# A change to a kernel

A Trainium2 kernel in Tile for eight cores. Each change is traced through the code before it is run; then its result is given, and at the end why.

## The inputs

From the reference program:

~~~python
kernel_name = 'mk_recurrent_d1_jaxref_r4_e6720c'
~~~

The reference program's inputs, by name, type and shape, before any split over the cores:

~~~text
L0_attn_x: bfloat16 [1, 2048, 512]
L0_attn_W_DQ: bfloat16 [128, 512]
L0_attn_W_UQ: bfloat16 [2048, 128]
L0_attn_W_QR: bfloat16 [1024, 128]
L0_attn_W_DKV: bfloat16 [128, 512]
L0_attn_W_UK: bfloat16 [2048, 128]
L0_attn_W_UV: bfloat16 [2048, 128]
L0_attn_W_KR: bfloat16 [64, 512]
L0_attn_W_O: bfloat16 [512, 2048]
L0_ffn_weight: bfloat16 [512, 512]
L0_ffn_lora_A: bfloat16 [8, 16, 512]
L0_ffn_lora_B: bfloat16 [8, 512, 16]
L0_ffn_router_w: bfloat16 [8, 512]
~~~

## The kernel

This version passes the check below. Lines that stand in the diff are not repeated here, as marked.

~~~python
import math
import ml_dtypes
import numpy as np
import concourse.bass as bass
import concourse.tile as tile
from concourse import mybir
BF = mybir.dt.bfloat16
# ... lines 8 to 15 stand in the diff
SCALE = 1.0 / math.sqrt(192.0)
CLIP = 80.0
HI = math.exp(CLIP * SCALE)
LO = math.exp(-CLIP * SCALE)
# ... lines 20 to 27 stand in the diff
    ident = np.eye(128)
    p = np.zeros((64, 64))
    prot = np.zeros((64, 64))
    for j in range(32):
        p[2 * j, j] = 1
        p[2 * j + 1, 32 + j] = 1
        prot[2 * j + 1, j] = -1
        prot[2 * j, 32 + j] = 1
    perm2 = np.zeros((128, 256))
    for b in range(2):
        perm2[64 * b : 64 * b + 64, 64 * b : 64 * b + 64] = p
# ... lines 39 to 125 stand in the diff
        for b in range(2):
# ... lines 127 to 253 stand in the diff
            for k in range(4):
# ... lines 255 to 458 stand in the diff
~~~

## The check

Each version is built for the chip and then run in the instruction-level simulator with its race detector on. The run must end, and the outputs must be finite and agree with the reference within bounds. A version can fail by a data race, a semaphore race, a deadlock, NaN or inf, wrong values, a read of memory that it has not written, or a refusal by the build. The simulator fills memory that was never written with NaN and refuses most reads of bytes that still belong to an earlier tile. Tile gives a tile its slot at its first write; tiles of one tag take their slots in the order in which the code first writes them, while other ready work may be reordered; a deadlock over slots is found when the kernel is built.

## Change 1, to the kernel above

~~~diff
--- before.py
+++ after.py
@@ -8,8 +8,8 @@
 F32 = mybir.dt.float32
 ALU = mybir.AluOpType
 ACT = mybir.ActivationFunctionType
+ENG = mybir.EngineType
 GROUP = [list(range(8))]
-S_LEN = 2048
 D = 512
 H = 16
 NQ = 256
@@ -20,8 +20,12 @@
 def input_shard_spec():
     eight = ("core_a", "core_b", "hbm")
     return {
+        "L0_attn_W_UQ": (eight, None),
+        "L0_attn_W_UK": (eight, None),
+        "L0_attn_W_QR": (eight, None),
         "L0_attn_W_UV": (eight, None),
         "L0_attn_W_O": (None, eight),
+        "L0_ffn_weight": (eight, None),
     }
 def _consts():
     bf = ml_dtypes.bfloat16
@@ -39,87 +43,147 @@
         perm2[64 * b : 64 * b + 64, 128 + 64 * b : 128 + 64 * b + 64] = prot
     permk = np.zeros((128, 256))
     permk[:64] = np.concatenate([p, p, prot, prot], axis=1)
-    cb = np.concatenate([ident, perm2, permk, np.ones((128, 128))], axis=1).astype(bf)
+    cb = np.concatenate([ident, perm2, permk], axis=1).astype(bf)
     inv = 10000.0 ** (-np.arange(0, 64, 2, dtype=np.float32) / 64)
     f = inv[np.arange(128) % 32]
-    cf = np.zeros((8, 128, 512), np.float32)
+    cfk = np.zeros((8, 128, 512), np.float32)
+    cfq = np.zeros((8, 128, 512), np.float32)
     cm = np.zeros((8, 128, 16), np.float32)
-    part = np.arange(128)
-    kr, kl = part // 16, part % 16
     for r in range(8):
-        ang = (8 * np.arange(NQ) + r).astype(np.float32)[None, :] * f[:, None]
-        cf[r, :, :256] = np.cos(ang)
-        cf[r, :, 256:] = np.sin(ang)
-        cm[r] = (8 * np.arange(16)[None, :] + r) >= (8 * kl + kr)[:, None]
-    return cb, cf, cm.astype(bf)
+        for tab, pos in ((cfk, 256 * r + np.arange(NQ)), (cfq, 8 * np.arange(NQ) + r)):
+            ang = pos.astype(np.float32)[None, :] * f[:, None]
+            tab[r, :, :256] = np.cos(ang)
+            tab[r, :, 256:] = np.sin(ang)
+        cm[r] = (8 * np.arange(16)[None, :] + r) >= np.arange(128)[:, None]
+    return cb, cfk, cfq.astype(bf), cm.astype(bf)
 def kernel(tc: tile.TileContext, ins: dict, outs: list) -> None:
     nc = tc.nc
     out = outs[0]
     a = {k.replace("L0_", ""): v[:] for k, v in ins.items()}
-    cb_np, cf_np, cm_np = _consts()
+    cb_np, cfk_np, cfq_np, cm_np = _consts()
     cb_d = nc.inline_tensor(cb_np, name="cbt")
-    cf_d = nc.inline_tensor(cf_np, name="cft")
+    cfk_d = nc.inline_tensor(cfk_np, name="cfkt")
+    cfq_d = nc.inline_tensor(cfq_np, name="cfqt")
     cm_d = nc.inline_tensor(cm_np, name="cmt")
-    pid_s = nc.sync.partition_id()
-    pid_a = nc.scalar.partition_id()
+    pid = nc.sync.partition_id()
     with (
         tc.sbuf_pool(name="w", bufs=1) as w,
         tc.sbuf_pool(name="work", bufs=2) as wk,
         tc.psum_pool(name="ps", bufs=2) as ps,
     ):
-        xt = w.tile([128, 2, D], BF, name="xt")
-        xv = a["attn_x"][0].rearrange("(b p r) d -> r p b d", b=2, r=8)
-        nc.sync.dma_start(out=xt[:], in_=xv[bass.ds(pid_s, 1)][0])
-        cb = w.tile([128, 768], BF, name="cb")
-        nc.scalar.dma_start(out=cb[:], in_=cb_d[:])
-        ident = cb[:, 0:128]
-        perm2 = cb[:, 128:384]
-        permk = cb[0:64, 384:640]
-        ones = cb[:, 640:768]
-        wdkv = w.tile([128, D], BF, name="wdkv")
-        nc.sync.dma_start(out=wdkv[:], in_=a["attn_W_DKV"])
-        wkr = w.tile([64, D], BF, name="wkr")
-        nc.sync.dma_start(out=wkr[:], in_=a["attn_W_KR"])
-        cf = w.tile([128, 512], F32, name="cf")
-        nc.scalar.dma_start(out=cf[:], in_=cf_d[bass.ds(pid_a, 1)][0])
-        wdq = w.tile([128, D], BF, name="wdq")
-        nc.scalar.dma_start(out=wdq[:], in_=a["attn_W_DQ"])
-        cm = w.tile([128, 16], BF, name="cm")
-        nc.scalar.dma_start(out=cm[:], in_=cm_d[bass.ds(pid_a, 1)][0])
-        wuq = w.tile([128, H, 128], BF, name="wuq")
-        nc.sync.dma_start(out=wuq[:], in_=a["attn_W_UQ"].rearrange("(h p) c -> p h c", p=128))
-        wuk = w.tile([128, H, 128], BF, name="wuk")
-        nc.sync.dma_start(out=wuk[:], in_=a["attn_W_UK"].rearrange("(h p) c -> p h c", p=128))
-        wqr = w.tile([128, 8, 128], BF, name="wqr")
-        nc.scalar.dma_start(out=wqr[:], in_=a["attn_W_QR"].rearrange("(t p) c -> p t c", p=128))
-        wuv = w.tile([128, 2, 128], BF, name="wuv")
-        nc.sync.dma_start(out=wuv[:], in_=a["attn_W_UV"].rearrange("(h p) c -> p h c", p=128))
-        wo = w.tile([128, 4, 256], BF, name="wo")
-        nc.sync.dma_start(out=wo[:], in_=a["attn_W_O"].rearrange("(t p) c -> p t c", p=128))
-        wf = w.tile([128, 4, D], BF, name="wf")
-        nc.scalar.dma_start(out=wf[:], in_=a["ffn_weight"].rearrange("(t p) c -> p t c", p=128))
-        la = w.tile([128, D], BF, name="la")
-        nc.scalar.dma_start(out=la[:], in_=a["ffn_lora_A"].rearrange("e r d -> (e r) d"))
-        lb = w.tile([128, 4, 8, 16], BF, name="lb")
-        for k in range(4):
-            nc.sync.dma_start(
-                out=lb[:, k],
-                in_=a["ffn_lora_B"][:, 128 * k : 128 * k + 128, :].rearrange("e p r -> p e r"),
-            )
-        rw = w.tile([8, D], BF, name="rw")
-        nc.scalar.dma_start(out=rw[:], in_=a["ffn_router_w"])
-        def big(dt=F32, name="S"):
-            return ps.tile([128, 2, 512 if dt == F32 else 1024], dt, tag="S", name=name)
-        def misc(dt=F32, name="M"):
-            return ps.tile([128, 512 if dt == F32 else 1024], dt, tag="M", name=name)
-        xn = w.tile([128, 2, D], BF, name="xn")
-        st = w.tile([128, 2, 6], F32, name="st")
-        mv = w.tile([128, 2, 2], F32, name="mv")
-        rs = w.tile([128, 2], F32, name="rs")
-        eps = w.tile([128, 1], F32, name="eps")
-        nc.vector.memset(eps[:], 1e-5)
+        wall = w.tile([128, 8, 512], BF, name="wall")
+        kc = w.tile([128, 8, NQ], BF, name="kc")
+        kr = w.tile([128, 8, NQ], BF, name="kr")
+        cn = w.tile([128, 8, NQ], BF, name="cn")
+        wfall = w.tile([128, 8, 4, 64], BF, name="wfall")
+        bm = w.tile([128, 8, 2, D], BF, name="bm")
+        yall = [w.tile([128, 8, 256], BF, name=f"yall{c}") for c in range(4)]
+        with (
+            tc.collective(
+                replica_groups=GROUP,
+                shared_outs=[t[:] for t in (wall, kc, kr, cn, wfall, bm, *yall)],
+                sems=10,
+            ) as cc,
+            tc.manual_schedule(engines={ENG.PE, ENG.Activation, ENG.DVE, ENG.Pool, ENG.SP}),
+        ):
+            sems = iter(cc.sems)
+            body(tc, nc, cc, sems, a, out, w, wk, ps, pid,
+                 (cb_d, cfk_d, cfq_d, cm_d), (wall, kc, kr, cn, wfall, bm, yall))
+def body(tc, nc, cc, sems, a, out, w, wk, ps, pid, consts, shared):
+    cb_d, cfk_d, cfq_d, cm_d = consts
+    wall, kc, kr, cn, wfall, bm, yall = shared
+    def send(dst, src, pattern):
+        sem = next(sems)
+        inc = cc.remote_dma_broadcast_einops(dst, src, remote_sem=sem, repeat=pattern)
+        return lambda: cc.wait_inc(sem, inc, acquire=[dst])
+    nc.scalar.preload_act_table_set("natural_log_exp_and_others")
+    cb = w.tile([128, 640], BF, name="cb")
+    nc.scalar.dma_start(out=cb[:], in_=cb_d[:])
+    ident = cb[:, 0:128]
+    perm2 = cb[:, 128:384]
+    permk = cb[0:64, 384:640]
+    wdkv = w.tile([128, D], BF, name="wdkv")
+    nc.sync.dma_start(out=wdkv[:], in_=a["attn_W_DKV"])
+    wkr = w.tile([64, D], BF, name="wkr")
+    nc.sync.dma_start(out=wkr[:], in_=a["attn_W_KR"])
+    wuq = w.tile([128, 2, 128], BF, name="wuq")
+    nc.scalar.dma_start(out=wuq[:], in_=a["attn_W_UQ"].rearrange("(h p) c -> p h c", p=128))
+    wuk = w.tile([128, 2, 128], BF, name="wuk")
+    nc.scalar.dma_start(out=wuk[:], in_=a["attn_W_UK"].rearrange("(h p) c -> p h c", p=128))
+    wqr = w.tile([128, 128], BF, name="wqr")
+    nc.scalar.dma_start(out=wqr[:], in_=a["attn_W_QR"])
+    xk = w.tile([128, 2, D], BF, name="xk")
+    xkv = a["attn_x"][0].rearrange("(r b p) d -> r b p d", b=2, r=8)
+    for b in range(2):
+        nc.sync.dma_start(out=xk[:, b, :], in_=xkv[bass.ds(pid, 1), b][0])
+    cfk = w.tile([128, 512], F32, name="cfk")
+    nc.sync.dma_start(out=cfk[:], in_=cfk_d[bass.ds(pid, 1)][0])
+    xq = w.tile([128, 2, D], BF, name="xq")
+    xqv = a["attn_x"][0].rearrange("(b p r) d -> r p b d", b=2, r=8)
+    nc.sync.dma_start(out=xq[:], in_=xqv[bass.ds(pid, 1)][0])
+    wdq = w.tile([128, D], BF, name="wdq")
+    nc.sync.dma_start(out=wdq[:], in_=a["attn_W_DQ"])
+    cfq = w.tile([128, 512], BF, name="cfq")
+    nc.sync.dma_start(out=cfq[:], in_=cfq_d[bass.ds(pid, 1)][0])
+    cm = w.tile([128, 16], BF, name="cm")
+    nc.sync.dma_start(out=cm[:], in_=cm_d[bass.ds(pid, 1)][0])
+    wf = w.tile([64, D], BF, name="wf")
+    nc.sync.dma_start(out=wf[:], in_=a["ffn_weight"])
+    wuv = w.tile([128, 2, 128], BF, name="wuv")
+    nc.sync.dma_start(out=wuv[:], in_=a["attn_W_UV"].rearrange("(h p) c -> p h c", p=128))
+    wo = w.tile([128, 4, 256], BF, name="wo")
+    nc.sync.dma_start(out=wo[:], in_=a["attn_W_O"].rearrange("(t p) c -> p t c", p=128))
+    la = w.tile([128, D], BF, name="la")
+    nc.sync.dma_start(out=la[:], in_=a["ffn_lora_A"].rearrange("e r d -> (e r) d"))
+    rw = w.tile([8, D], BF, name="rw")
+    nc.sync.dma_start(out=rw[:], in_=a["ffn_router_w"])
+    lb = w.tile([128, 4, 8, 16], BF, name="lb")
+    for k in range(4):
+        nc.sync.dma_start(
+            out=lb[:, k],
+            in_=a["ffn_lora_B"][:, 128 * k : 128 * k + 128, :].rearrange("e p r -> p e r"),
+        )
+    xe = w.tile([128, 4, 256], BF, name="xe")
+    xev = a["attn_x"][0].rearrange("(c q r) (h e) -> r h q c e", c=4, r=8, h=2)
+    for h in range(2):
+        nc.sync.dma_start(out=xe[64 * h : 64 * h + 64], in_=xev[bass.ds(pid, 1), h][0])
+    ones = w.tile([128, 128], BF, name="ones")
+    nc.gpsimd.memset(ones[:], 1.0)
+    eps = w.tile([128, 1], F32, name="eps")
+    nc.vector.memset(eps[:], 1e-5)
+    def big(dt=F32, name="S"):
+        return ps.tile([128, 2, 512 if dt == F32 else 1024], dt, tag="S", name=name)
+    def misc(dt=F32, name="M"):
+        return ps.tile([128, 512 if dt == F32 else 1024], dt, tag="M", name=name)
+    flat = lambda t: t.rearrange("p a b -> p (a b)")
+    wdkvT = w.tile([128, 4, 128], BF, name="wdkvT")
+    t = misc(BF)
+    for k in range(4):
+        nc.tensor.transpose(t[:, 128 * k : 128 * k + 128], wdkv[:, 128 * k : 128 * k + 128], ident)
+    nc.scalar.copy(out=flat(wdkvT[:]), in_=t[:, 0:512])
+    wkrT = w.tile([128, 4, 256], BF, name="wkrT")
+    t = big()
+    for k in range(4):
+        nc.tensor.matmul(
+            t[:, k // 2, 256 * (k % 2) : 256 * (k % 2) + 256],
+            wkr[:, 128 * k : 128 * k + 128], permk, start=True, stop=True,
+        )
+    nc.scalar.copy(out=flat(wkrT[:]), in_=flat(t[:]))
+    wme = w.tile([128, 512], BF, name="wme")
+    t = misc()
+    for u in range(2):
+        nc.tensor.matmul(t[:, 128 * u : 128 * u + 128], wuq[:, u, :], wuk[:, u, :], start=True, stop=True)
+    nc.tensor.matmul(t[:, 256:512], wqr[:], perm2, start=True, stop=True)
+    nc.scalar.copy(out=wme[:], in_=t[:])
+    got_w = send(wall[:], wme[:], "R p f -> S p R f")
+    def layernorm(xt, name):
+        st = w.tile([128, 2, 6], F32, name="st" + name)
+        mv = w.tile([128, 2, 2], F32, name="mv" + name)
+        rs = w.tile([128, 2], F32, name="rs" + name)
+        xn = w.tile([128, 2, D], BF, name="xn" + name)
         for b in range(2):
             nc.vector.bn_stats(out=st[:, b, :], in_=xt[:, b, :])
+        for b in range(2):
             nc.vector.bn_aggr(out=mv[:, b, :], in_=st[:, b, :])
         nc.scalar.activation(out=rs[:], in_=mv[:, :, 1], func=ACT.Ln, bias=eps[:])
         nc.scalar.activation(out=rs[:], in_=rs[:], func=ACT.Exp, scale=-0.5)
@@ -127,127 +191,109 @@
             nc.vector.tensor_scalar(
                 xn[:, b, :], xt[:, b, :], mv[:, b, 0:1], rs[:, b : b + 1], ALU.subtract, ALU.mult
             )
-        wdkvT = w.tile([128, 4, 128], BF, name="wdkvT")
-        t = misc(BF)
-        for k in range(4):
-            nc.tensor.transpose(t[:, 128 * k : 128 * k + 128], wdkv[:, 128 * k : 128 * k + 128], ident)
-        nc.scalar.copy(out=wdkvT[:].rearrange("p a b -> p (a b)"), in_=t[:, 0:512])
-        wkrT = w.tile([128, 4, 256], BF, name="wkrT")
-        t = big()
-        for k in range(4):
-            nc.tensor.matmul(
-                t[:, k // 2, 256 * (k % 2) : 256 * (k % 2) + 256],
-                wkr[:, 128 * k : 128 * k + 128], permk, start=True, stop=True,
-            )
-        nc.scalar.copy(out=wkrT[:].rearrange("p a b -> p (a b)"), in_=t[:].rearrange("p a b -> p (a b)"))
-        xnT = w.tile([128, 4, NQ], BF, name="xnT")
+        return xn
+    def transposed(xn, name):
+        xT = w.tile([128, 4, NQ], BF, name=name)
         for b in range(2):
             t = misc(BF)
             for k in range(4):
                 nc.tensor.transpose(
                     t[:, 128 * k : 128 * k + 128], xn[:, b, 128 * k : 128 * k + 128], ident
                 )
-            nc.vector.tensor_copy(
-                out=xnT[:, :, 128 * b : 128 * b + 128],
+            eng = nc.scalar.copy if b else nc.vector.tensor_copy
+            eng(
+                out=xT[:, :, 128 * b : 128 * b + 128],
                 in_=t[:, 0:512].rearrange("p (a b) -> p a b", a=4),
             )
-        kv_me = w.tile([128, 2, NQ], BF, name="kv_me")
-        kz = w.tile([128, 2, 16, 128], BF, name="kz")
-        nc.gpsimd.memset(kz[64:128, 0], 0.0)
-        nc.gpsimd.memset(kz[0:64, 1], 0.0)
-        t = misc()
+        return xT
+    xkn = layernorm(xk, "k")
+    xkT = transposed(xkn, "xkT")
+    kc_me = w.tile([128, NQ], BF, name="kc_me")
+    kr_me = w.tile([128, NQ], BF, name="kr_me")
+    cn_me = w.tile([128, NQ], BF, name="cn_me")
+    t = misc()
+    for k in range(4):
+        nc.tensor.matmul(t[:, 0:NQ], wdkvT[:, k, :], xkT[:, k, :], start=k == 0, stop=k == 3)
+    nc.scalar.copy(out=kc_me[:], in_=t[:, 0:NQ])
+    got_kc = send(kc[:], kc_me[:], "R p f -> S p R f")
+    t = big()
+    for v in range(2):
         for k in range(4):
-            nc.tensor.matmul(t[:, 0:NQ], wdkvT[:, k, :], xnT[:, k, :], start=k == 0, stop=k == 3)
-        nc.scalar.copy(out=kv_me[:, 0, :], in_=t[:, 0:NQ])
+            nc.tensor.matmul(
+                t[:, v, 0:NQ], wkrT[:, k, 128 * v : 128 * v + 128], xkT[:, k, :],
+                start=k == 0, stop=k == 3,
+            )
+    ru = wk.tile([128, NQ], F32, name="ru")
+    rr = wk.tile([128, NQ], F32, name="rr")
+    nc.vector.tensor_tensor(ru[:], t[:, 0, 0:NQ], cfk[:, 0:256], ALU.mult)
+    nc.vector.tensor_tensor(rr[:], t[:, 1, 0:NQ], cfk[:, 256:512], ALU.mult)
+    nc.vector.tensor_tensor(kr_me[:], ru[:], rr[:], ALU.add)
+    got_kr = send(kr[:], kr_me[:], "R p f -> S p R f")
+    t = misc(BF)
+    for b in range(2):
+        nc.tensor.transpose(t[:, 128 * b : 128 * b + 128], kc_me[:, 128 * b : 128 * b + 128], ident)
+    nc.scalar.copy(out=cn_me[:], in_=t[:, 0:256])
+    got_cn = send(cn[:], cn_me[:], "R p f -> S p R f")
+    wdqT = w.tile([128, 4, 128], BF, name="wdqT")
+    t = misc(BF)
+    for k in range(4):
+        nc.tensor.transpose(t[:, 128 * k : 128 * k + 128], wdq[:, 128 * k : 128 * k + 128], ident)
+    nc.scalar.copy(out=flat(wdqT[:]), in_=t[:, 0:512])
+    xqn = layernorm(xq, "q")
+    xqT = transposed(xqn, "xqT")
+    cq = w.tile([128, NQ], BF, name="cq")
+    t = misc()
+    for k in range(4):
+        nc.tensor.matmul(t[:, 0:NQ], wdqT[:, k, :], xqT[:, k, :], start=k == 0, stop=k == 3)
+    nc.scalar.copy(out=cq[:], in_=t[:, 0:NQ])
+    got_w()
+    qc = w.tile([128, H, NQ], BF, name="qc")
+    qr = w.tile([128, 8, NQ], BF, name="qr")
+    def q_content(b, g):
+        cols = slice(128 * b, 128 * b + 128)
+        t = big()
+        for u in range(8):
+            nc.tensor.matmul(
+                t[:, u // 4, 128 * (u % 4) : 128 * (u % 4) + 128],
+                wall[:, u, 128 * g : 128 * g + 128], cq[:, cols], start=True, stop=True,
+            )
+        nc.scalar.copy(
+            out=qc[:, 8 * g : 8 * g + 8, cols],
+            in_=t[:].rearrange("p a (h q) -> p (a h) q", q=128),
+        )
+    def q_rope(b, g):
+        cols = slice(128 * b, 128 * b + 128)
         t = big()
         for v in range(2):
-            for k in range(4):
+            for u in range(4):
                 nc.tensor.matmul(
-                    t[:, v, 0:NQ], wkrT[:, k, 128 * v : 128 * v + 128], xnT[:, k, :],
-                    start=k == 0, stop=k == 3,
+                    t[:, v, 128 * u : 128 * u + 128],
+                    wall[:, 4 * g + u, 256 + 128 * v : 384 + 128 * v], cq[:, cols], start=True, stop=True,
                 )
-        ru = wk.tile([128, NQ], F32, name="ru")
-        rr = wk.tile([128, NQ], F32, name="rr")
-        nc.vector.tensor_tensor(ru[:], t[:, 0, 0:NQ], cf[:, 0:256], ALU.mult)
-        nc.vector.tensor_tensor(rr[:], t[:, 1, 0:NQ], cf[:, 256:512], ALU.mult)
-        nc.vector.tensor_tensor(kv_me[:, 1, :], ru[:], rr[:], ALU.add)
-        kv = w.tile([128, 8, 2, NQ], BF, name="kv")
-        with tc.collective(replica_groups=GROUP, shared_outs=[kv[:]], sems=1) as cc:
-            (sem,) = cc.sems
-            inc = cc.remote_dma_broadcast_einops(
-                kv[:], kv_me[:], remote_sem=sem, repeat="R p v f -> S p R v f"
-            )
-            cc.wait_inc(sem, inc, acquire=[kv[:]])
-        wdqT = w.tile([128, 4, 128], BF, name="wdqT")
+        ru = wk.tile([128, 4, 128], BF, name="ru2")
+        rr = wk.tile([128, 4, 128], BF, name="rr2")
+        for v, dst in ((0, ru), (1, rr)):
+            nc.vector.tensor_tensor(
+                dst[:], t[:, v, :].rearrange("p (a b) -> p a b", a=4),
+                cfq[:, 256 * v + 128 * b : 256 * v + 128 * b + 128].unsqueeze(1).to_broadcast([128, 4, 128]),
+                ALU.mult,
+            )
+        nc.vector.tensor_tensor(qr[:, 4 * g : 4 * g + 4, cols], ru[:], rr[:], ALU.add)
+    q_content(0, 0)
+    q_rope(0, 0)
+    q_content(0, 1)
+    q_rope(0, 1)
+    state = {}
+    def share_ffn():
+        wf_me = w.tile([128, 4, 64], BF, name="wf_me")
         t = misc(BF)
         for k in range(4):
-            nc.tensor.transpose(t[:, 128 * k : 128 * k + 128], wdq[:, 128 * k : 128 * k + 128], ident)
-        nc.scalar.copy(out=wdqT[:].rearrange("p a b -> p (a b)"), in_=t[:, 0:512])
-        cq = w.tile([128, NQ], BF, name="cq")
-        t = misc()
-        for k in range(4):
-            nc.tensor.matmul(t[:, 0:NQ], wdqT[:, k, :], xnT[:, k, :], start=k == 0, stop=k == 3)
-        nc.scalar.copy(out=cq[:], in_=t[:, 0:NQ])
-        qc = w.tile([128, H, NQ], BF, name="qc")
-        am = w.tile([128, H, 128], BF, name="am")
-        for g in range(2):
-            t = big()
-            for u in range(8):
-                h = 8 * g + u
-                nc.tensor.matmul(
-                    t[:, u // 4, 128 * (u % 4) : 128 * (u % 4) + 128],
-                    wuq[:, h, :], wuk[:, h, :], start=True, stop=True,
-                )
-            eng = nc.scalar.copy if g else nc.vector.tensor_copy
-            eng(
-                out=am[:, 8 * g : 8 * g + 8, :].rearrange("p a b -> p (a b)"),
-                in_=t[:].rearrange("p a b -> p (a b)"),
-            )
-        for g in range(4):
-            t = big()
-            for u in range(4):
-                s = 4 * g + u
-                nc.tensor.matmul(
-                    t[:, u // 2, NQ * (u % 2) : NQ * (u % 2) + NQ],
-                    am[:, 2 * (s % 8) + s // 8, :], cq[:], start=True, stop=True,
-                )
-            eng = nc.scalar.copy if g % 2 else nc.vector.tensor_copy
-            eng(
-                out=qc[:, 4 * g : 4 * g + 4, :].rearrange("p a b -> p (a b)"),
-                in_=t[:].rearrange("p a b -> p (a b)"),
-            )
-        wqrT = w.tile([128, 8, 256], BF, name="wqrT")
-        for g in range(2):
-            t = big()
-            for u in range(4):
-                nc.tensor.matmul(
-                    t[:, u // 2, 256 * (u % 2) : 256 * (u % 2) + 256],
-                    wqr[:, 4 * g + u, :], perm2, start=True, stop=True,
-                )
-            nc.scalar.copy(
-                out=wqrT[:, 4 * g : 4 * g + 4, :].rearrange("p a b -> p (a b)"),
-                in_=t[:].rearrange("p a b -> p (a b)"),
-            )
-        qr = w.tile([128, 8, NQ], BF, name="qr")
-        for g in range(4):
-            t = big()
-            for v in range(2):
-                for u in range(2):
-                    nc.tensor.matmul(
-                        t[:, v, NQ * u : NQ * u + NQ],
-                        wqrT[:, 2 * g + u, 128 * v : 128 * v + 128], cq[:], start=True, stop=True,
-                    )
-            ru = wk.tile([128, 2, NQ], F32, name="ru2")
-            rr = wk.tile([128, 2, NQ], F32, name="rr2")
-            nc.vector.tensor_tensor(
-                ru[:], t[:, 0, :].rearrange("p (a b) -> p a b", a=2),
-                cf[:, 0:256].unsqueeze(1).to_broadcast([128, 2, NQ]), ALU.mult,
-            )
-            nc.vector.tensor_tensor(
-                rr[:], t[:, 1, :].rearrange("p (a b) -> p a b", a=2),
-                cf[:, 256:512].unsqueeze(1).to_broadcast([128, 2, NQ]), ALU.mult,
-            )
-            nc.vector.tensor_tensor(qr[:, 2 * g : 2 * g + 2, :], ru[:], rr[:], ALU.add)
+            nc.tensor.transpose(
+                t[:, 64 * k : 64 * k + 64], wf[:, 128 * k : 128 * k + 128], ident[0:64, 0:64]
+            )
+        nc.vector.tensor_copy(out=flat(wf_me[:]), in_=t[:, 0:256])
+        state["wf"] = send(wfall[:], wf_me[:], "R p k f -> S p R k f")
+    def share_vo():
         woT = w.tile([128, 2, D], BF, name="woT")
         for u in range(2):
             t = misc(BF)
@@ -255,204 +301,217 @@
                 nc.tensor.transpose(
                     t[:, 128 * k : 128 * k + 128], wo[:, k, 128 * u : 128 * u + 128], ident
                 )
-            nc.scalar.copy(out=woT[:, u, :], in_=t[:, 0:512])
+            nc.vector.tensor_copy(out=woT[:, u, :], in_=t[:, 0:512])
         b_me = w.tile([128, 2, D], BF, name="b_me")
-        t = big()
         for u in range(2):
-            nc.tensor.matmul(t[:, u, :], wuv[:, u, :], woT[:, u, :], start=True, stop=True)
-        nc.vector.tensor_copy(out=b_me[:], in_=t[:])
-        bm = w.tile([128, 8, 2, D], BF, name="bm")
-        with tc.collective(replica_groups=GROUP, shared_outs=[bm[:]], sems=1) as cc:
-            (sem,) = cc.sems
-            inc = cc.remote_dma_broadcast_einops(
-                bm[:], b_me[:], remote_sem=sem, repeat="R p v f -> S p R v f"
-            )
-            cc.wait_inc(sem, inc, acquire=[bm[:]])
-        wfT = w.tile([128, 4, D], BF, name="wfT")
-        for k in range(4):
-            t = misc(BF)
-            for u in range(4):
-                nc.tensor.transpose(
-                    t[:, 128 * u : 128 * u + 128], wf[:, u, 128 * k : 128 * k + 128], ident
-                )
-            nc.vector.tensor_copy(out=wfT[:, k, :], in_=t[:, 0:512])
-        laT = w.tile([128, 4, 136], BF, name="laT")
+            t = misc()
+            nc.tensor.matmul(t[:], wuv[:, u, :], woT[:, u, :], start=True, stop=True)
+            nc.vector.tensor_copy(out=b_me[:, u, :], in_=t[:])
+        state["bm"] = send(bm[:], b_me[:], "R p v f -> S p R v f")
+    laT = w.tile([128, 4, 136], BF, name="laT")
+    lbT = w.tile([128, D], BF, name="lbT")
+    axT = w.tile([128, 2, 128], BF, name="axT")
+    gate = w.tile([128, 4, 256], F32, name="gate")
+    def lora_weights():
         t = misc(BF)
         for k in range(4):
             nc.tensor.transpose(t[:, 136 * k : 136 * k + 128], la[:, 128 * k : 128 * k + 128], ident)
             nc.tensor.transpose(
                 t[:, 136 * k + 128 : 136 * k + 136], rw[:, 128 * k : 128 * k + 128], ident[0:8, 0:8]
             )
-        nc.vector.tensor_copy(out=laT[:].rearrange("p a b -> p (a b)"), in_=t[:, 0:544])
-        lbT = w.tile([128, D], BF, name="lbT")
+        nc.scalar.copy(out=flat(laT[:]), in_=t[:, 0:544])
         t = misc(BF)
         for u in range(4):
             nc.tensor.transpose(
                 t[:, 128 * u : 128 * u + 128], lb[:, u].rearrange("p e r -> p (e r)"), ident
             )
         nc.scalar.copy(out=lbT[:], in_=t[:, 0:512])
-        gate = w.tile([128, 2, D], F32, name="gate")
-        for b in range(2):
-            t = misc()
-            for k in range(4):
+    def route(b):
+        t = misc()
+        for k in range(4):
+            nc.tensor.matmul(
+                t[:, 0:136], xqT[:, k, 128 * b : 128 * b + 128], laT[:, k, :],
+                start=k == 0, stop=k == 3,
+            )
+        lg = wk.tile([128, 8], F32, name="lg")
+        nc.vector.tensor_copy(out=lg[:], in_=t[:, 128:136])
+        top = wk.tile([128, 8], F32, name="top")
+        nc.vector.max(out=top[:], in_=lg[:])
+        pr = wk.tile([128, 8], F32, name="pr")
+        nm = wk.tile([128, 1], F32, name="nm")
+        nc.vector.tensor_scalar(nm[:], top[:, 0:1], -1.0, None, ALU.mult)
+        nc.scalar.activation(out=pr[:], in_=lg[:], func=ACT.Exp, bias=nm[:], scale=1.0)
+        rest = wk.tile([128, 8], F32, name="rest")
+        two = wk.tile([128, 8], F32, name="two")
+        nc.vector.memset(two[:, 2:8], -3.0e38)
+        nc.vector.tensor_copy(out=two[:, 0:2], in_=top[:, 0:2])
+        nc.vector.match_replace(out=rest[:], in_to_replace=two[:], in_values=lg[:], imm_value=-3.0e38)
+        keep = wk.tile([128, 8], F32, name="keep")
+        nc.vector.tensor_tensor(keep[:], lg[:], rest[:], ALU.not_equal)
+        wd = wk.tile([128, 8], F32, name="wd")
+        nc.vector.tensor_tensor(wd[:], pr[:], keep[:], ALU.mult)
+        sm = wk.tile([128, 1], F32, name="sm")
+        nc.vector.reduce_sum(out=sm[:], in_=wd[:], axis=mybir.AxisListType.X)
+        rc = wk.tile([128, 1], F32, name="rc")
+        nc.vector.reciprocal(out=rc[:], in_=sm[:])
+        nc.vector.tensor_scalar(wd[:], wd[:], rc[:], 2.0, ALU.mult, ALU.mult)
+        ax = wk.tile([128, 8, 16], BF, name="ax")
+        nc.vector.tensor_tensor(
+            ax[:], t[:, 0:128].rearrange("p (e r) -> p e r", e=8),
+            wd[:].unsqueeze(2).to_broadcast([128, 8, 16]), ALU.mult,
+        )
+        return ax
+    def route_end(b, ax):
+        tt = misc(BF)
+        nc.tensor.transpose(tt[:, 0:128], ax[:].rearrange("p e r -> p (e r)"), ident)
+        nc.vector.tensor_copy(out=axT[:, b, :], in_=tt[:, 0:128])
+    def gate_of(b):
+        z = misc()
+        for u in range(2):
+            q = slice(128 * b + 64 * u, 128 * b + 64 * u + 64)
+            for k in range(5):
+                for h in range(2):
+                    o = z[64 * h : 64 * h + 64, 256 * u : 256 * u + 256]
+                    if k < 4:
+                        nc.tensor.matmul(
+                            o, xqT[:, k, q], wfall[:, 4 * h : 4 * h + 4, k, :], start=k == 0, stop=False
+                        )
+                    else:
+                        nc.tensor.matmul(
+                            o, axT[:, b, 64 * u : 64 * u + 64], lbT[:, 256 * h : 256 * h + 256],
+                            start=False, stop=True,
+                        )
+        zc = wk.tile([128, 512], F32, name="zc")
+        nc.vector.tensor_scalar(zc[:], z[:], -80.0, None, ALU.max)
+        nc.scalar.activation(out=zc[:], in_=zc[:], func=ACT.Exp, scale=-1.0)
+        nc.scalar.activation(out=zc[:], in_=zc[:], func=ACT.Ln, bias=1.0)
+        nc.scalar.activation(out=zc[:], in_=zc[:], func=ACT.Exp, scale=-1.0)
+        nc.vector.tensor_tensor(
+            gate[:, 2 * b : 2 * b + 2, :], z[:].rearrange("p (a b) -> p a b", a=2),
+            zc[:].rearrange("p (a b) -> p a b", a=2), ALU.mult,
+        )
+    lo, hi = slice(0, 64), slice(64, 128)
+    def blk(tile_, j, rows):
+        return tile_[rows, j // 2, 128 * (j % 2) : 128 * (j % 2) + 128]
+    def width(c, j):
+        return 64 - 16 * max(0, j - 4 * c)
+    def scores(c, j):
+        wd = width(c, j)
+        q = slice(64 * c + 64 - wd, 64 * c + 64)
+        s = big()
+        pt = wk.tile([128, 1024], BF, name="pt", bufs=6)
+        A, B = s[:, 0, 0 : 8 * wd], s[:, 1, 0 : 8 * wd]
+        def mm(o, k, rows, rhs, first, last):
+            nc.tensor.matmul(o, blk(k, j, rows), rhs, start=first, stop=last)
+        mm(A, kc, lo, qc[lo, 0:8, q], True, False)
+        mm(B, kc, hi, qc[hi, 8:16, q], True, False)
+        mm(A, kc, hi, qc[hi, 0:8, q], False, False)
+        mm(B, kc, lo, qc[lo, 8:16, q], False, False)
+        mm(A, kr, lo, qr[lo, :, q], False, True)
+        mm(B, kr, hi, qr[hi, :, q], False, True)
+        pv = pt[:, 0 : 16 * wd]
+        nc.scalar.activation(
+            out=pv.rearrange("p (a b) -> p a b", a=2), in_=s[:, :, 0 : 8 * wd], func=ACT.Exp, scale=SCALE
+        )
+        nc.vector.tensor_scalar(pv, pv, HI, LO, ALU.min, ALU.max)
+        p3 = pv.rearrange("p (h q) -> p h q", h=H)
+        if j >= 4 * c:
+            nc.vector.tensor_tensor(
+                p3[:, :, 0:16], p3[:, :, 0:16],
+                cm[:].unsqueeze(1).to_broadcast([128, H, 16]), ALU.mult,
+            )
+        if j == 0:
+            state["acc", c] = wk.tile([128, H, 64], BF, name="acc")
+            nc.vector.tensor_copy(out=state["acc", c][:], in_=p3)
+        else:
+            av = state["acc", c][:, :, 64 - wd :]
+            nc.vector.tensor_tensor(av, av, p3, ALU.add)
+        return p3
+    def values(c, j, p3):
+        wd = width(c, j)
+        if j == 0:
+            state["o", c] = [ps.tile([128, 8, 64], F32, tag="O", name="O") for _ in range(2)]
+        first, last = j == 0, j == 4 * c + 3
+        o0, o1 = (o[:, :, 64 - wd :] for o in state["o", c])
+        def mm(o, rows, g, st, sp):
+            nc.tensor.matmul(o, blk(cn, j, rows), p3[rows, 8 * g : 8 * g + 8, :], start=st, stop=sp)
+        mm(o0, lo, 0, first, False)
+        mm(o1, hi, 1, first, False)
+        mm(o0, hi, 0, False, last)
+        mm(o1, lo, 1, False, last)
+    def normalise(c):
+        acc = state["acc", c][:].rearrange("p h q -> p (h q)")
+        l0, l1 = misc(), misc()
+        for l, rows, g, st in ((l0, lo, 0, True), (l1, hi, 1, True), (l0, hi, 0, False), (l1, lo, 1, False)):
+            nc.tensor.matmul(l[:], ones[rows, :], acc[rows, 512 * g : 512 * g + 512], start=st, stop=not st)
+        oT = state["oT", c] = wk.tile([128, H, 64], BF, name="oT")
+        for g, l in enumerate((l0, l1)):
+            rl = wk.tile([128, 512], F32, name="rl")
+            nc.scalar.activation(out=rl[:], in_=l[:], func=ACT.Ln)
+            nc.scalar.activation(out=rl[:], in_=rl[:], func=ACT.Exp, scale=-1.0)
+            nc.vector.tensor_tensor(
+                oT[:, 8 * g : 8 * g + 8, :], state["o", c][g][:],
+                rl[:].rearrange("p (h q) -> p h q", q=64), ALU.mult,
+            )
+    def project(c):
+        oT = state["oT", c]
+        t = misc()
+        for u in range(H):
+            for h in range(2):
                 nc.tensor.matmul(
-                    t[:, 0:136], xnT[:, k, 128 * b : 128 * b + 128], laT[:, k, :],
-                    start=k == 0, stop=k == 3,
+                    t[64 * h : 64 * h + 64, 0:256], oT[:, u, :],
+                    bm[:, u % 8, u // 8, 256 * h : 256 * h + 256], start=u == 0, stop=u == H - 1,
                 )
-            lg = wk.tile([128, 8], F32, name="lg")
-            nc.vector.tensor_copy(out=lg[:], in_=t[:, 128:136])
-            top = wk.tile([128, 8], F32, name="top")
-            nc.vector.max(out=top[:], in_=lg[:])
-            pr = wk.tile([128, 8], F32, name="pr")
-            nm = wk.tile([128, 1], F32, name="nm")
-            nc.vector.tensor_scalar(nm[:], top[:, 0:1], -1.0, None, ALU.mult)
-            nc.scalar.activation(out=pr[:], in_=lg[:], func=ACT.Exp, bias=nm[:], scale=1.0)
-            rest = wk.tile([128, 8], F32, name="rest")
-            two = wk.tile([128, 8], F32, name="two")
-            nc.vector.memset(two[:, 2:8], -3.0e38)
-            nc.vector.tensor_copy(out=two[:, 0:2], in_=top[:, 0:2])
-            nc.vector.match_replace(out=rest[:], in_to_replace=two[:], in_values=lg[:], imm_value=-3.0e38)
-            keep = wk.tile([128, 8], F32, name="keep")
-            nc.vector.tensor_tensor(keep[:], lg[:], rest[:], ALU.not_equal)
-            wd = wk.tile([128, 8], F32, name="wd")
-            nc.vector.tensor_tensor(wd[:], pr[:], keep[:], ALU.mult)
-            sm = wk.tile([128, 1], F32, name="sm")
-            nc.vector.reduce_sum(out=sm[:], in_=wd[:], axis=mybir.AxisListType.X)
-            rc = wk.tile([128, 1], F32, name="rc")
-            nc.vector.reciprocal(out=rc[:], in_=sm[:])
-            nc.vector.tensor_scalar(wd[:], wd[:], rc[:], 2.0, ALU.mult, ALU.mult)
-            ax = wk.tile([128, 8, 16], BF, name="ax")
-            nc.vector.tensor_tensor(
-                ax[:], t[:, 0:128].rearrange("p (e r) -> p e r", e=8),
-                wd[:].unsqueeze(2).to_broadcast([128, 8, 16]), ALU.mult,
-            )
-            tt = misc(BF)
-            nc.tensor.transpose(tt[:, 0:128], ax[:].rearrange("p e r -> p (e r)"), ident)
-            axT = wk.tile([128, 128], BF, name="axT")
-            nc.vector.tensor_copy(out=axT[:], in_=tt[:, 0:128])
-            z = misc()
-            for k in range(4):
-                nc.tensor.matmul(
-                    z[:], xnT[:, k, 128 * b : 128 * b + 128], wfT[:, k, :], start=k == 0, stop=False
-                )
-            nc.tensor.matmul(z[:], axT[:], lbT[:], start=False, stop=True)
-            th = wk.tile([128, D], F32, name="th")
-            nc.scalar.activation(out=th[:], in_=z[:], func=ACT.Tanh, scale=0.5)
-            nc.vector.tensor_scalar(th[:], th[:], 0.5, 0.5, ALU.mult, ALU.add)
-            nc.vector.tensor_tensor(gate[:, b, :], z[:], th[:], ALU.mult)
-        cn = w.tile([128, 16, 128], BF, name="cn")
-        kc = w.tile([128, 16, 128], BF, name="kc")
-        def relay(eng, dst, v, p, g):
-            eng(
-                out=dst[p, 4 * g : 4 * g + 4, :].rearrange("p j (r l) -> p j r l", r=8),
-                in_=kv[p, :, v, 64 * g : 64 * g + 64].rearrange("p r (j l) -> p j r l", j=4),
-            )
-        for g in range(4):
-            relay(nc.vector.tensor_copy, kc, 0, slice(0, 128), g)
-            relay(nc.scalar.copy, kz[:, 0], 1, slice(0, 64), g)
-            relay(nc.gpsimd.tensor_copy, kz[:, 1], 1, slice(64, 128), g)
-        def kblk(v, j):
-            return kz[:, v - 1, j, :] if v else kc[:, j, :]
-        for g in range(2):
-            t = ps.tile([128, 1024], BF, tag="M", name="cnp")
-            for u in range(8):
-                nc.tensor.transpose(t[:, 128 * u : 128 * u + 128], kblk(0, 8 * g + u), ident)
-            eng = nc.scalar.copy if g else nc.vector.tensor_copy
-            eng(out=cn[:, 8 * g : 8 * g + 8, :].rearrange("p a b -> p (a b)"), in_=t[:])
-        oT = w.tile([128, 2, H, 128], BF, name="oT")
-        units = [(c, j) for c in range(4) for j in range(4 * c + 4)]
-        state = {}
-        def scores(c, j):
-            m = max(0, j - 4 * c)
-            wd = 64 - 16 * m
-            i0 = 64 * c + 16 * m
-            s = big()
-            pt = wk.tile([128, 1024], BF, name="pt", bufs=4)
-            if wd >= 48:
-                for g in range(2):
-                    o = s[:, g, 0 : 8 * wd]
-                    nc.tensor.matmul(
-                        o, kblk(0, j), qc[:, 8 * g : 8 * g + 8, i0 : i0 + wd], start=True, stop=False
-                    )
-                    nc.tensor.matmul(o, kblk(1 + g, j), qr[:, :, i0 : i0 + wd], start=False, stop=True)
-                src = s[:, :, 0 : 8 * wd]
-                dst = pt[:, 0 : 16 * wd].rearrange("p (a b) -> p a b", a=2)
+        sg = wk.tile([128, 256], F32, name="sg")
+        nc.vector.tensor_tensor(sg[:], t[:, 0:256], gate[:, c, :], ALU.mult)
+        y = wk.tile([128, 256], BF, name="y")
+        nc.vector.tensor_tensor(y[:], sg[:], xe[:, c, :], ALU.add)
+        send(yall[c][:], y[:], "R p f -> S p R f")()
+        ov = out[0].rearrange("(c q r) (h e) -> c h q r e", c=4, r=8, h=2)
+        for h in range(2):
+            nc.sync.dma_start(out=ov[c, h], in_=yall[c][64 * h : 64 * h + 64])
+    share_ffn()
+    share_vo()
+    lora_weights()
+    got_kc()
+    got_kr()
+    got_cn()
+    units = [(c, j) for c in range(4) for j in range(4 * c + 4)]
+    start_of = {c: next(i for i, u in enumerate(units) if u[0] == c) for c in range(4)}
+    n = len(units)
+    probs = {}
+    extra = {
+        2: [lambda: state.update(ax0=route(0))],
+        4: [lambda: route_end(0, state["ax0"]), lambda: q_content(1, 0)],
+        5: [lambda: q_rope(1, 0)],
+        6: [lambda: state.update(ax1=route(1)), lambda: q_content(1, 1)],
+        7: [lambda: q_rope(1, 1)],
+        8: [lambda: state["wf"](), lambda: gate_of(0)],
+        9: [lambda: route_end(1, state["ax1"])],
+        10: [lambda: gate_of(1)],
+    }
+    done_s = 0
+    for i in range(n):
+        c, j = units[i]
+        ahead = 3 if j < 2 else 2 if j < 4 * c + 2 else 1
+        while done_s < min(n, i + ahead + 1):
+            probs[done_s] = scores(*units[done_s])
+            for f in extra.pop(done_s, []):
+                f()
+            done_s += 1
+            for k in [k for k in state.get("due", []) if k[0] <= done_s]:
+                state["due"].remove(k)
+                k[1]()
+        values(c, j, probs.pop(i))
+        if j == 4 * c + 3:
+            def norm(c=c):
+                normalise(c)
+            def proj(c=c):
+                if c == 0:
+                    state["bm"]()
+                project(c)
+            if c == 3:
+                norm()
+                proj()
             else:
-                o = s[:, 0, 0 : 16 * wd]
-                nc.tensor.matmul(o, kblk(0, j), qc[:, :, i0 : i0 + wd], start=True, stop=False)
-                for g in range(2):
-                    nc.tensor.matmul(
-                        s[:, 0, 8 * wd * g : 8 * wd * g + 8 * wd],
-                        kblk(1 + g, j), qr[:, :, i0 : i0 + wd], start=False, stop=g == 1,
-                    )
-                src, dst = o, pt[:, 0 : 16 * wd]
-            nc.scalar.activation(out=dst, in_=src, func=ACT.Exp, scale=SCALE)
-            pv = pt[:, 0 : 16 * wd]
-            nc.vector.tensor_scalar(pv, pv, HI, LO, ALU.min, ALU.max)
-            p3 = pv.rearrange("p (h q) -> p h q", h=H)
-            if j >= 4 * c:
-                nc.vector.tensor_tensor(
-                    p3[:, :, 0:16], p3[:, :, 0:16],
-                    cm[:].unsqueeze(1).to_broadcast([128, H, 16]), ALU.mult,
-                )
-            if j == 0:
-                state[c] = wk.tile([128, H, 64], BF, name="acc")
-                nc.vector.tensor_copy(out=state[c][:], in_=p3)
-            else:
-                av = state[c][:, :, 64 - wd :]
-                nc.vector.tensor_tensor(av, av, p3, ALU.add)
-            return p3, wd
-        def values(c, j, p3, wd):
-            if j == 0:
-                state["o"] = ps.tile([128, 2, 8, 64], F32, tag="O", name="O", bufs=1)
-            last = j == 4 * c + 3
-            for g in range(2):
-                nc.tensor.matmul(
-                    state["o"][:, g, :, 64 - wd :], cn[:, j, :], p3[:, 8 * g : 8 * g + 8, :],
-                    start=j == 0, stop=last,
-                )
-            if last:
-                acc = state[c][:].rearrange("p h q -> p (h q)")
-                ln = wk.tile([128, 2, 512], F32, name="ln")
-                for g in range(2):
-                    l = misc()
-                    nc.tensor.matmul(l[:], ones, acc[:, 512 * g : 512 * g + 512], start=True, stop=True)
-                    nc.scalar.activation(out=ln[:, g, :], in_=l[:], func=ACT.Ln)
-                rc = wk.tile([128, 2, 512], F32, name="rcl")
-                nc.scalar.activation(out=rc[:], in_=ln[:], func=ACT.Exp, scale=-1.0)
-                nc.vector.tensor_tensor(
-                    oT[:, c // 2, :, 64 * (c % 2) : 64 * (c % 2) + 64],
-                    state["o"][:].rearrange("p g h q -> p (g h) q"),
-                    rc[:].rearrange("p a (h q) -> p (a h) q", q=64), ALU.mult,
-                )
-                if c % 2:
-                    project(c // 2)
-        def project(b):
-            t = misc()
-            for u in range(H):
-                h = 2 * (u % 8) + u // 8
-                nc.tensor.matmul(
-                    t[:], oT[:, b, u, :], bm[:, h // 2, h % 2, :],
-                    start=u == 0, stop=u == H - 1,
-                )
-            sg = wk.tile([128, D], F32, name="sg")
-            nc.vector.tensor_tensor(sg[:], t[:], gate[:, b, :], ALU.mult)
-            y = wk.tile([128, D], BF, name="y")
-            nc.vector.tensor_tensor(y[:], sg[:], xt[:, b, :], ALU.add)
-            yall = w.tile([128, 8, D], BF, name=f"yall{b}")
-            with tc.collective(replica_groups=GROUP, shared_outs=[yall[:]], sems=1) as cc:
-                (sem,) = cc.sems
-                inc = cc.remote_dma_broadcast_einops(
-                    yall[:], y[:], remote_sem=sem, repeat="R p f -> S p R f"
-                )
-                cc.wait_inc(sem, inc, acquire=[yall[:]])
-            nc.sync.dma_start(
-                out=out[0].rearrange("(b p r) d -> b p r d", b=2, r=8)[b], in_=yall[:]
-            )
-        prev = None
-        for c, j in units:
-            cur = (c, j, *scores(c, j))
-            if prev:
-                values(*prev)
-            prev = cur
-        values(*prev)
+                state.setdefault("due", []).extend([(done_s + 1, norm), (done_s + 4, proj)])
~~~

### Trace

1. Hunks in order.
- Header: adds `ENG`, drops `S_LEN`.
- Shard spec: UQ, UK, QR and ffn_weight become row shards.
- `_consts`: `ones` leaves `cb` (640 wide); `cfk`, bf16 `cfq`, new `cm`.
- Setup: one collective, 10 sems, 10 shared tiles, manual schedule of five engines; all loads with `pid` are on `nc.sync`.
- Weights, layernorm, K side, Q side: per-core products broadcast by `send`; PSUM tags S and M.
- FFN: sharded `wf`, gate by Exp/Ln, column tiles.
- Attention: 64-row matmuls, tag O as two one-bank tiles, `pt` bufs=6, `extra` and `due` lists.

2. Names and shapes. `S_LEN` has no reader in the new text. W_UQ of 2048 rows becomes 256, so `"(h p) c"` gives h=2, matching `[128, 2, 128]`. W_QR gives 128 rows, ffn_weight 64. `cb` is 128+256+256 = 640, and `permk = cb[0:64, 384:640]` still fits. `ones` is written by `nc.gpsimd.memset` before `normalise` reads it. Every `bass.ds(pid, 1)` is used on the queue whose register it is.

3. PSUM space. S is two slots of 2 banks, M two of 1, and O now inherits bufs=2 at `[128, 8, 64]` F32 = 2048 bytes, 1 bank. The sum is 4+2+2 = 8 banks, exactly full.

4. Head and position maps. Core u sends heads 2u and 2u+1; `wall[:, u, 128*g...]` lands in `qc` slot 8g+u, hence head 2(s%8)+s//8, which is the order `bm[:, u % 8, u // 8, ...]` uses. `qr[lo, t]` is head 2t (slot t, A), `qr[hi, t]` head 2t+1 (slot 8+t, B). `permk` duplicates the key rotation in both halves, so hi rows of `kr` hold valid keys.

5. Mask. Core r now holds key positions 256r..256r+255, so `blk(..., j)` is keys 128j..128j+127. The first 16 query columns of a diagonal unit with m = j-4c are positions 512c+128m+8i+r, against keys 512c+128m+kl. That is `(8*i + r) >= kl`, the new `cm`. `cfk` uses 256r+i, `cfq` 8i+r; both agree with `xkv` and `xqv`.

6. Sends. wall, kc, kr, cn, wf, bm and four y make ten uses of `next(sems)` against `sems=10`. Each semaphore has a single broadcast and a single wait. Waits come before first reads: `got_w()` before `q_content(0, 0)`; `got_kc/kr/cn` before the units; `state["wf"]()` before `gate_of(0)`; `state["bm"]()` before `project(0)`. Could a wait hold back a send that a peer needs? Every core emits wall, kc, kr, cn, then waits for wall, then sends wf and bm, then waits for kc. The order is the same on all cores and no send depends on a later wait, so no cycle forms.

7. Slots of O under program order. Unit starts are 0, 4, 12, 24, n=40. If `values(1, 0)` preceded `normalise(0)`, PE would wait for a slot freed only by later PE work. i=0: ahead 3, scores 0..3, done_s=4. i=1: score 4, done_s=5. i=2 and 3: targets 4 and 5, nothing. After values 3, due = (6, norm), (9, proj). i=4: target 8; score 5 makes done_s=6 and norm runs, inside the while, before `values(1, 0)`. i=5: score 8, then extra 8 writes gate 0, done_s=9, proj runs.

8. Middle and end. i=11: target 13, score 12, due (14, 17). i=12: score 13 gives 14, norm before `values(2, 0)`; i=13 gives 17, proj. i=23: target 25, due (26, 29). i=24 reaches 26 first, again before values. c=3 runs both at once. The O rotation closes in every group.

9. Other tags. `pt`: done_s before a new score is at most i+3, so the new tile needs values of index i-3 or earlier, already emitted. `acc`: c=2 is written at score 12, after norm(0); two slots suffice. M: `route` finishes reading `t` in its own call; `normalise` takes both slots, reads both, then returns. S tiles are consumed in the function that writes them. `ax` is read at extras 4 and 9, after 2 and 6.

10. Query readiness. Group c=2 first needs columns 128.. at score 12; `q_content(1, ·)` and `q_rope(1, ·)` are emitted at 4 to 7. `gate_of(1)` at 10 follows `route_end(1)` at 9, and `project(2)` comes at 29.

11. Row tiles in one bank. The Trainium skill's PSUM page says writes from different row tiles into the same bank × quadrant at once collide. `scores` issues A lo, B hi, A hi, B lo, A lo, B hi. Can A hi overlap A lo? A hi uses the same 64 rows as B hi, which starts no earlier than A lo and has the same column count. The TensorE page states that matmuls start and end in program order, so A hi can stream only after B hi, by when A lo has streamed. The same interleave stands in `values` (o0 lo, o1 hi, o0 hi, o1 lo) and in `normalise`. Across units, o1 lo is followed by o0 lo on the same rows. The stagger separates them, though by only a few ns.

12. Accumulation flags. `first` for A, B, o0, o1 each clears its own bank; units with j=0 have width 64, so the start covers the whole O bank. In `gate_of`, u=1's start clears bits of u=0's quadrants, but u=0's five steps are already finished and data survive. h=0 and h=1 are different quadrants. `project` likewise has M=64 at partitions 0 and 64.

13. Gate arithmetic. max(z,-80), exp(-z) ≤ 5.6e34, ln(1+·), exp(-·) is the sigmoid, finite in fp32. Exp and Ln share the preloaded set. `bias=1.0` is a scalar bias; ScalarE takes immediate scale and bias by the ScalarE page. Each `tensor_tensor` has at most one PSUM input: `z` with `zc`, O with `rl`, `t` with `gate`.

14. Output. `xe` and `ov` both use position 512c+8q+r and feature 256h+e; `y` at partition 64h+q agrees. `y` has two slots for four chunks, so c=2 rewrites c=0's source. The send that reads it is a traced access of the tile, and the wait for chunk 0 is emitted far earlier; the helper's internals are not printed.

15. Weighing. No certain fault was found. The riskiest new accesses are the 64-row matmuls that share a bank, closed by `mm(B, kc, hi, ...)` standing between the two writes to A, and the O reuse, closed by `(done_s + 1, norm)`. The remaining doubt lies in the collision model and the `y` reuse. The forecast is a pass.

Verdict before the run: it passes the check (chance of passing: 77 in 100).

### Result

The version failed with a data race.

~~~text
concourse.bass_interp.WorkerRaceCondition: Worker process crashed during simulation: 1 (exit code 1), 2 (exit code 1), 3 (exit code 1), 4 (exit code 1), 5 (exit code 1), 7 (exit code 1), 8 (exit code 1)
Worker 1 raised bass_rust.PsumBankConflict: PSUM bank conflict (core 0): PE WRITE(S_386) and the earlier PE WRITE(S_386) both use PSUM bank 2, partitions 0-31, and nothing orders them: the earlier instruction is PE instruction #216 and engine PE is only synchronized with PE instructions through #190. PSUM collision: two Tensor Engine matmuls from different row tiles (stationary operands at SBUF partitions 0 and 64, tiling mode 64x128) write the same PSUM bank quadrant (partitions 0-127 and 0-127) without ordering. The PE array runs different row tiles of one tiling mode concurrently; on trn2 t [cut]
Prior Instruction I-388 :  PE Matmult wait:S[Activation_88]>=15 out=[dt.float32@S_386_set:[[1024, 128], [1, 512]]] in=[dt.bfloat16@qc_284_set:[[4096, 64], [256, 8], [1, 64]], dt.bfloat16@kc_106_set:[[2048, 64], [1, 128]]] start_tensor_calc=True stop_tensor_calc=False tile_size=(64, 128) tile_position=(0, 0) ldweights=False  layer=timed_kernel
Current Instruction I-390 :  PE Matmult out=[dt.float32@S_386_set:[[1024, 128], [1, 512]]] in=[dt.bfloat16@qc_284_set+262144:[[4096, 64], [256, 8], [1, 64]], dt.bfloat16@kc_106_set+131072:[[2048, 64], [1, 128]]] start_tensor_calc=False stop_tensor_calc=False tile_size=(64, 128) tile_position=(64, 0) ldweights=False  layer=timed_kernel
Prior Instruction Traceback:
File "kernel.py", line 90, in kernel
body(tc, nc, cc, sems, a, out, w, wk, ps, pid,
File "kernel.py", line 498, in body
probs[done_s] = scores(*units[done_s])
File "kernel.py", line 406, in scores
mm(A, kc, lo, qc[lo, 0:8, q], True, False)
~~~

## Trying a fix

The message, cut near its end, names two PE writes to S_386: I-388 at tile_position (0, 0) and I-390 at (64, 0), both tile_size (64, 128), on the same PSUM bank quadrants. PE is synchronized with itself only through #190, and the earlier write is #216. They are `mm(A, kc, lo, ...)` and `mm(A, kc, hi, ...)`; the write to B between them supplies no wait, so step 11's queue-order argument fails. Splitting the 128-row contraction set this off. A repair must keep each bank to one row tile of a mode. Contracting `kc` over all 128 rows leaves A with `lo` and B with `hi` for `kr`, needs no extra bank and gives the same sums. `values` and `normalise` have the same slip and become full-row too.

~~~diff
--- before.py
+++ after.py
@@ -391,5 +391,5 @@
             zc[:].rearrange("p (a b) -> p a b", a=2), ALU.mult,
         )
-    lo, hi = slice(0, 64), slice(64, 128)
+    lo, hi, full = slice(0, 64), slice(64, 128), slice(0, 128)
     def blk(tile_, j, rows):
         return tile_[rows, j // 2, 128 * (j % 2) : 128 * (j % 2) + 128]
@@ -404,8 +404,6 @@
         def mm(o, k, rows, rhs, first, last):
             nc.tensor.matmul(o, blk(k, j, rows), rhs, start=first, stop=last)
-        mm(A, kc, lo, qc[lo, 0:8, q], True, False)
-        mm(B, kc, hi, qc[hi, 8:16, q], True, False)
-        mm(A, kc, hi, qc[hi, 0:8, q], False, False)
-        mm(B, kc, lo, qc[lo, 8:16, q], False, False)
+        mm(A, kc, full, qc[:, 0:8, q], True, False)
+        mm(B, kc, full, qc[:, 8:16, q], True, False)
         mm(A, kr, lo, qr[lo, :, q], False, True)
         mm(B, kr, hi, qr[hi, :, q], False, True)
@@ -436,13 +434,11 @@
         def mm(o, rows, g, st, sp):
             nc.tensor.matmul(o, blk(cn, j, rows), p3[rows, 8 * g : 8 * g + 8, :], start=st, stop=sp)
-        mm(o0, lo, 0, first, False)
-        mm(o1, hi, 1, first, False)
-        mm(o0, hi, 0, False, last)
-        mm(o1, lo, 1, False, last)
+        mm(o0, full, 0, first, last)
+        mm(o1, full, 1, first, last)
     def normalise(c):
         acc = state["acc", c][:].rearrange("p h q -> p (h q)")
         l0, l1 = misc(), misc()
-        for l, rows, g, st in ((l0, lo, 0, True), (l1, hi, 1, True), (l0, hi, 0, False), (l1, lo, 1, False)):
-            nc.tensor.matmul(l[:], ones[rows, :], acc[rows, 512 * g : 512 * g + 512], start=st, stop=not st)
+        for g, l in enumerate((l0, l1)):
+            nc.tensor.matmul(l[:], ones[:], acc[:, 512 * g : 512 * g + 512], start=True, stop=True)
         oT = state["oT", c] = wk.tile([128, H, 64], BF, name="oT")
         for g, l in enumerate((l0, l1)):
~~~

No bank now receives two 64-row tiles: A sees full then `lo`, B full then `hi`, and the O and M banks only full-row writes. Slots and bank totals are unchanged. A full-row write followed by a 64-row one mixes tiling modes in one bank, much as the `la` and `rw` transposes of the passing kernel do. The remaining risk is a fault hidden behind the first scores, such as the broadcast chunks or bf16 rotation accuracy. A pass is likelier than not. Chance of passing: 80 in 100.

The patched version passed the check.

The passing run confirms the cause: all three split groups are accepted once full-row; no run tested the `values` or `normalise` hunk alone. The fault is cured, though not run on a chip; the 64-row split of `kc`, `cn` and `ones`, with its possible overlap, is given up. "must keep each bank to one row tile" is too strong: a wait would also do. "the O and M banks only full-row writes" is false: M takes 64-row `wf` and 8-row `rw` transposes. "No bank now receives two 64-row tiles" holds within each tile only: tag S also held the 64-row `wkr` products, from the low rows, in both banks of a slot, one of which later takes `B` from the high rows; the copy into `wkrT` stands between those uses.

## Why change 1 failed

The rule, from the Trainium skill's PSUM page: different row tiles may not access one PSUM bank at the same time, and software must keep them apart. Before the change, every matmul of `scores` contracted over all 128 partitions: `kblk(0, j)` took the whole of `kc`, and the zero-padded keys in `kz` did the same for `kblk(1 + g, j)`. The failing lines split the `kc` contraction. On trn2 the page records error 1004 or silently wrong sums when such writes coincide; whether this interleave makes them coincide was not run.

The trace in hindsight. Step 11 found the right pair and the right rule, then closed it falsely: "A hi can stream only after B hi, by when A lo has streamed." That turns a predicted stagger of a few ns into an ordering. In-order start and end of matmuls does not keep row tiles from overlapping; the TensorE page has them running together about 4 ns apart. The two row tiles written into one `A` were visible before the run. Step 15 repeats the false closure.

Step 6 also erred in treating `got_w()` and the other waits as stops in program order. By default `cc.wait_inc` executes nothing; later accesses to the acquired buffer wait. Its conclusion that no cycle forms is not contradicted: the patched version ran to its end. Step 14 leans on the same reading: the wait for chunk 0 acquires `yall[0]`, not `y`, so it orders nothing about the rewriting of `y`; the passing run reported no race on that reuse.

To carry over. When a change lets matmuls from different row tiles of one tiling mode write the same PSUM bank and quadrant, accumulating or not, as when a 128-row contraction is split in two, require something that orders the two row tiles' writes, or give each row tile its own bank. Neither queue order nor a matmul into another bank between them is such an ordering.
